# A change to a kernel

A Trainium2 kernel in raw Bass. Each change is traced through the code before it is run; then its result is given, and at the end why.

## The inputs

The reference program's inputs, by name, type and shape:

~~~text
L0_attn_x: float32 [2, 2048, 256]
L0_attn_Wq: float32 [256, 256]
L0_attn_bq: float32 [256]
L0_attn_Wk: float32 [256, 256]
L0_attn_bk: float32 [256]
L0_attn_Wv: float32 [256, 256]
L0_attn_bv: float32 [256]
L0_attn_Wo: float32 [256, 256]
L0_attn_bo: float32 [256]
L0_ffn_wqkv: float32 [2, 256, 1536]
L0_ffn_q_scale: float32 [2, 64]
L0_ffn_k_scale: float32 [2, 64]
L0_ffn_wo: float32 [2, 512, 256]
L0_ffn_ln_g: float32 [2, 256]
L0_ffn_ln_b: float32 [2, 256]
L0_ffn_w1: float32 [2, 256, 1364]
L0_ffn_b1: float32 [2, 1364]
L0_ffn_w2: float32 [2, 682, 256]
L0_ffn_b2: float32 [2, 256]
~~~

## The kernel

This version passes the check below. Parts that the changes do not touch are left out, as marked.

~~~python
from contextlib import ExitStack
import concourse.bass as bass
import numpy as np
from concourse import mybir
F32 = mybir.dt.float32
BF16 = mybir.dt.bfloat16
F32R = mybir.dt.float32r
ACT = mybir.ActivationFunctionType
ALU = mybir.AluOpType
AX = mybir.AxisListType
P = 128
B, T, C = 2, 2048, 256
NT = B * T // P
TB = T // P
H1, D1 = 16, 16
NH = B * H1
NC = C // P
# ... lines 18 to 23 left out
        nc.gpsimd.affine_select(out=ident[:], in_=ident[:], compare_op=ALU.not_equal, fill=1.0,
                                base=0, pattern=[[-1, P]], channel_multiplier=1).then_inc(made, 1)
# ... lines 26 to 30 left out
        self.t, self.skipped, self.turn = t, skipped, turn
        self.tiles = tiles
    def exists(self, d):
        return 0 <= self.t + self.skipped + d < self.tiles
    def layer(self, d):
        return (self.t + self.skipped + d) // NT
    def first(self, d):
        return self.turn is None and (self.t + self.skipped + d) % NT < 2
# ... lines 39 to 41 left out
    def tile(self, d):
        return (self.t + self.skipped + d) % 2 * TB + self.position(d)
    def slot(self, d, n=4):
        return (self.t + d) % n
# ... lines 46 to 58 left out
    def on(self, sem, per_step, when=lambda step: True):
        self.sems[sem.name] = (sem, per_step, when)
        self.fallen[sem.name] = 0
        return sem
    def upto(self, sem, count):
        self.eng.wait_ge(sem, count - self.fallen[sem.name])
    def fall(self, steps):
        for sem, per_step, when in self.sems.values():
# ... lines 67 to 71 left out
    t, skipped = segments[0][0], 0
    for first, steps, turns in segments:
# ... lines 74 to 85 left out
GROUP = 4
QKV_LEAD = 4
def project_phase(nc, ins, x_sb, V1, qk_dram, ident, identb):
    with ExitStack() as ctx:
        sb = lambda n, s, d=F32: ctx.enter_context(nc.sbuf_tensor(n, s, d))
        ps = lambda n, s, d=F32: ctx.enter_context(nc.psum_tensor(n, s, d))
        sem = nc.alloc_semaphore
# ... lines 93 to 100 left out
        stats = sb("stats0", [P, 4, 6])
        mv = sb("mv0", [P, 4, 2])
        rstd = sb("rstd0", [P, 4])
# ... lines 104 to 122 left out
        stats_made, mv_made, var_made, rstd_made, nmr_made = (sem(f"{n}0_made") for n in ("stats", "mv", "var", "rstd", "nmr"))
# ... lines 124 to 133 left out
        exists = lambda v: 0 <= v < NT
# ... lines 135 to 152 left out
        def _(dve):
            for t in steps:
# ... lines 155 to 188 left out
                if exists(t - 2):
                    v = t - 2
                    g, at = v // GROUP, v % GROUP
# ... lines 192 to 253 left out
        def _(act):
# ... lines 255 to 258 left out
            for t in steps:
# ... lines 260 to 272 left out
                if exists(t):
# ... lines 274 to 278 left out
                    nc.scalar.copy(V1[:, b * H1:(b + 1) * H1, t % TB, :], psV[:, s, 0:C].rearrange("p (h d) -> p h d", h=H1)).then_inc(v_copied, 1)
                if exists(t - 2):
                    v = t - 2
                    g, at = v // GROUP, v % GROUP
# ... lines 283 to 285 left out
                    nc.scalar.copy(hiT[:, g % 2, :, at * P:(at + 1) * P], psR[:, v % 2].rearrange("p (c t) -> p c t", c=4)).then_inc(qkT_rounded, 1)
SPLIT_ROWS = 3 * D1
SCORE_ROWS = SPLIT_ROWS + 2
SECOND = P // 2
BLOCKS = T // 512
# ... lines 291 to 294 left out
VW = 32
HALF = 256
LEAD = 5
AHEAD = BLOCKS * (TB + LEAD) - 1
# ... lines 299 to 312 stand in the diff
        nc.gpsimd.affine_select(out=mask_sb[:, keys], in_=mask_sb[:, keys], compare_op=ALU.is_ge, fill=NO_KEY,
# ... lines 314 to 320 stand in the diff
        sem = nc.alloc_semaphore
        q_stack = sb("q_stack", [P, BODY, T], F32R)
        k_stack = sb("k_stack", [P, BODY, T], F32R)
        v_ones = sb("v_ones", [P, BODY, TB, VW])
# ... lines 325 to 337 left out
        for_max_loaded, for_scores_loaded, rows_loaded = ([sem(f"{name}_loaded{slot}") for slot in range(BODY)] for name in ("for_max", "for_scores", "rows"))
# ... lines 339 to 419 left out
        def _(pool):
# ... lines 421 to 430 left out
            def split_max_and_v(r, slot, n):
                pool.wait_ge(maxima_taken, r + 1)
                chain(nc.gpsimd.tensor_copy(m_parts[:, 0:TB].bitcast(F32R), head_max[:, slot]))
                nc.gpsimd.tensor_tensor(out=m_parts[:, TB:2 * TB], in0=head_max[:, slot], in1=m_parts[:, 0:TB], op=ALU.subtract).then_inc(m_parts_made, 1)
                nc.gpsimd.tensor_copy(v_ones[:, slot, :, 0:D1], V1[:, n]).then_inc(v_made, 1)
            def head(r, n, left):
                if left > 1:
                    pool.wait_ge(raw_loaded, 16 * (r + 1))
                    nc.gpsimd.tensor_copy(raw_hi[:], raw[:]).then_inc(raw_rounded, 1)
                    pool.wait_ge(raw_rounded, r + 1)
                    nc.gpsimd.tensor_tensor(out=raw_lo[:], in0=raw[:], in1=raw_hi[:], op=ALU.subtract).then_inc(raw_split, 1)
                if left > 0:
# ... lines 443 to 449 stand in the diff
            def ring_unit():
                if len(ring["last"]) == UNITS:
                    pe.wait_ge(*ring["last"].pop(0))
                ring["item"] += 1
                return (ring["item"] - 1) % UNITS
# ... lines 455 to 457 left out
            def score_for_max(r, tile, block_of_keys, begun=None):
# ... lines 459 to 462 left out
                rows = slice(SECOND, SECOND + SPLIT_ROWS)
# ... lines 464 to 476 left out
            def score(r, s, j):
                item = BLOCKS * (TB * r + s) + j
# ... lines 479 to 510 left out
            def step(r, d, s, left, first=False):
# ... lines 512 to 541 left out
        def _(act):
# ... lines 543 to 546 left out
            def exponentiate(r, s, j):
                item = BLOCKS * (TB * r + s) + j
# ... lines 549 to 569 left out
        def _(dve):
# ... lines 571 to 582 left out
            def write_output(r, n, unit):
                next_item()
                item = aux[:, unit, 0].rearrange("p (c j d) -> p c j d", c=4, j=4)
# ... lines 586 to 608 left out
def output_phase(nc, ins, x_sb, QO, ident, x1_dram, load_weights):
    with ExitStack() as ctx:
        sb = lambda n, s, d=F32: ctx.enter_context(nc.sbuf_tensor(n, s, d))
        ps = lambda n, s, d=F32: ctx.enter_context(nc.psum_tensor(n, s, d))
        sem = nc.alloc_semaphore
# ... lines 614 to 617 left out
        oT = sb("oT2", [P, 4, C])
        y_normed = sb("y_normed", [P, 4, C])
        stats = sb("stats2", [P, 2, 4, 6])
        mv = sb("mv2", [P, 2, 4, 2])
        var_eps = sb("var_eps2", [P, 2, 4])
        minus_half = sb("minus_half2", [P, 1])
        rstd = sb("rstd2", [P, 2, 4])
# ... lines 625 to 630 left out
        stats_made, mv_made, var_made, rstd_made, nmr_made = ([sem(f"{x}2{j}_made") for j in range(2)] for x in ("stats", "mv", "var", "rstd", "nmr"))
# ... lines 632 to 677 left out
        def _(act):
            w = Waiter(act)
            w.on(oT_in_psum, 1), w.on(nmr_made[0], 1), w.on(nmr_made[1], 1)
            def normalise(dst, src, j, s, made):
                nc.scalar.activation(dst, src, ACT.Identity, bias=nmr[:, j, s:s + 1], scale=rstd[:, j, s:s + 1]).then_inc(made, 1)
            for st in walk(w, OUT_SEGMENTS, NT):
# ... lines 684 to 693 left out
                if st.exists(-5):
                    w.upto(nmr_made[1], st.t - 4)
                    normalise(x_sb[:, st.tile(-5), :], x1_sb[:, (st.t - 5) % 2, st.position(-5), :], 1, st.slot(-5), x1_normed)
# ... lines 697 to 728 left out
LAYERS = 2
FIRST, SECOND_OF_PAIR = 0, 1
H2, D2 = 8, 64
INNER = H2 * D2
HID = 682
HW = HID // P
HR = P // 2
HC = HW + 1
# ... lines 737 to 742 left out
PAIR = 2 * P
QKV = "kqv"
PLACES, LAYER_COLUMNS = {}, 0
for _name, _columns in (("k", NC * INNER), ("q", NC * INNER), ("v", NC * INNER), ("wo", INNER // P * C), ("w1", NC * W1_CHUNKS * P), ("w2", HC * C)):
    PLACES[_name] = (LAYER_COLUMNS, _columns)
# ... lines 748 to 764 stand in the diff
def here(step, d, of_pair):
    return step.exists(d) and of_pair in (None, step.tile_of_pair(0))
def hidden_stage(step):
    return -2 if step.tile_of_pair(0) == FIRST else 0
def last_layer(d):
    return lambda step: step.exists(d) and step.layer(d) == LAYERS - 1
def nth_last(step, d):
    before = sum((turns - 1) * steps for first, steps, turns in SEGMENTS if turns and first < NT)
    return step.t + before + d - (LAYERS - 1) * NT
def starts_layer(step, d):
    at = step.t + step.skipped + d
    return at // NT if step.turn is None and at in (0, NT) else None
def item_counts():
    ready, freed, n = {}, {}, {"ready": {"act": 0, "dve": 0}, "freed": {"act": 0, "dve": 0, "pool": 0}}
    t, skipped = SEGMENTS[0][0], 0
    for first, steps, turns in SEGMENTS:
        for _ in range(steps):
            step = Step(t, skipped, None, LAYERS * NT)
# ... lines 783 to 794 left out
class Weights:
    def __init__(self, nc, ctx):
        sb = lambda n, s, d=F32: ctx.enter_context(nc.sbuf_tensor(n, s, d))
        sem = nc.alloc_semaphore
        both = lambda n, s: (sb(f"{n}_hi", s, F32R), sb(f"{n}_lo", s, F32R))
# ... lines 800 to 814 left out
    def load_split(self, sp, split_dram, tiles, loaded, name, l):
        at, n = PLACES[name]
        shape = tiles[0].shape[1:]
        for part, tile in enumerate(tiles):
            source = split_dram[part, :, l * LAYER_COLUMNS + at:l * LAYER_COLUMNS + at + n]
            sp.dma_start(tile.bitcast(F32), source.rearrange("p (k n) -> p k n", k=shape[0])).then_inc(loaded, 16)
    def load_wqkv(self, sp, split_dram, i, l):
        self.load_split(sp, split_dram, [tile[:, i] for tile in self.wqkv], self.wqkv_loaded[i], QKV[i], l)
    def load_wo(self, sp, split_dram, l):
        self.load_split(sp, split_dram, [tile[:] for tile in self.wo], self.wo_loaded, "wo", l)
    def load_w1(self, sp, split_dram, l):
        self.load_split(sp, split_dram, [tile[:] for tile in self.w1], self.w1_loaded, "w1", l)
    def load_w2(self, sp, split_dram, l):
        self.load_split(sp, split_dram, [tile[:] for tile in self.w2], self.w2_loaded, "w2", l)
    def load(self, sp, ins, split_dram):
# ... lines 830 to 833 left out
        self.load_w2(sp, split_dram, 0)
        sp.dma_start(self.cos[:], ins["cos2"].rearrange("(t p) (a d) -> p t a d", p=P, a=2)).then_inc(self.loaded_dve, 16)
        sp.dma_start(self.sin[:], ins["sin2"].rearrange("(t p) (a d) -> p t a d", p=P, a=2)).then_inc(self.loaded_pool, 16)
        for name, tile, loaded in (("qk_scale", self.qk_scale, self.loaded_dve), ("b2", self.b2, self.loaded_pool)):
            sp.dma_start(tile[:], ins[name].partition_broadcast(P)).then_inc(loaded, 16)
# ... lines 839 to 845 stand in the diff
        (wqkv_hi, wqkv_lo), (wo_hi, wo_lo), (w1_hi, w1_lo), (w2_hi, w2_lo) = weights.wqkv, weights.wo, weights.w1, weights.w2
        qks_sb, cos_sb, sin_sb, b2_sb = weights.qk_scale, weights.cos, weights.sin, weights.b2
        lng_sb, lnb_sb, b1_sb, b1_dve = weights.ln_g, weights.ln_b, weights.b1, weights.b1_dve
        def buffers_in(space):
# ... lines 850 to 853 left out
                used[0] += n
                assert used[0] <= space.shape[1]
                names = "abcd"[:len(shape)]
                return view.rearrange(f"p ({' '.join(names)}) -> p {' '.join(names)}", **dict(zip(names, shape)))
# ... lines 858 to 863 stand in the diff
        carry_hi, carry_lo = sb("carry_hi", [P, 4, 1], F32R), sb("carry_lo", [P, 4, 1], F32R)
        squares = in_free(2, INNER)
        qk = in_free(2, INNER)
        qk_cos = in_free(2, INNER)
# ... lines 868 to 875 left out
        qT = sb("qT3", [P, 4, P])
        kT = sb("kT3", [P, 2, 2, 4, P])
# ... lines 878 to 882 left out
        PT = sb("PT3", [P, 4, 2, 2, P])
        oT_hi, oT_lo = sb("oT3_hi", [P, 4, P], F32R), sb("oT3_lo", [P, 4, P], F32R)
        x_mid = in_free(4, C)
        stats = sb("stats3", [P, 2, 6])
        mv = sb("mv3", [P, 2])
        var_eps = sb("var_eps3", [P, 1])
        rstd = sb("rstd3", [P, 1])
# ... lines 890 to 894 left out
        hn = sb("hn3", [P, 2, C])
        hT = sb("hT3", [P, NC, PAIR])
        hT_hi, hT_lo = sb("hT3_hi", [P, NC, PAIR], F32R), sb("hT3_lo", [P, NC, PAIR], F32R)
        act_hi, act_lo = sb("act3_hi", [P, HC, PAIR], F32R), sb("act3_lo", [P, HC, PAIR], F32R)
# ... lines 899 to 904 left out
        by_act, by_dve, by_pool = sem("read_by_act"), sem("read_by_dve"), sem("hidden_split_by_pool")
        ready_sem, freed_sem = {"act": for_act, "dve": for_dve}, {"act": by_act, "dve": by_dve, "pool": by_pool}
        loaded_act, loaded_dve, loaded_pool = weights.loaded_act, weights.loaded_dve, weights.loaded_pool
        wqkv_loaded, wo_loaded, w1_loaded, w2_loaded = weights.wqkv_loaded, weights.wo_loaded, weights.w1_loaded, weights.w2_loaded
# ... lines 909 to 914 stand in the diff
        cos_made, rot_made = sem("cos3_made"), sem("rot3_made")
        max_made, exps_made, rsums_made = sem("max3_made"), sem("exps3_made"), sem("rsums3_made")
        hstats_made, hmv_made, hrstd_made = sem("hstats_made"), sem("hmv_made"), sem("hrstd_made")
        gate_made, hidden_made, hidden_rounded = sem("gate_made"), sem("hidden_made"), sem("hidden_rounded")
        x_b2_made, norm2_floor, var_made = sem("x_b2_made"), sem("norm2_floor_made"), sem("var3_made")
        xT_rounded, oT_rounded, hT_rounded = sem("xT_rounded"), sem("oT_rounded"), sem("hT_rounded")
        fstats_made, fmv_made, fvar_made, frstd_made, fnmr_made = (sem(f"{x}_made") for x in ("fstats", "fmv", "fvar", "frstd", "fnmr"))
        last_x_written, x_normed, x_summed, out_stored = (sem(n) for n in ("last_x_written", "x_normed", "x_summed", "out_stored"))
# ... lines 923 to 925 left out
        of_second = lambda step: step.tile_of_pair(0) == SECOND_OF_PAIR
        def pieces_of(st):
            first = 3 if st.tile_of_pair(0) == FIRST else 0
            return [(p, slice(0, P if p < HW else HR)) for p in range(first, first + 3)]
# ... lines 930 to 947 stand in the diff
                        w.upto(x_summed, n - X1_SLOTS + 1)
                    sp.dma_start(x1_ring[:, slot], x1_dram[:, st.tile(-4)]).then_inc(x1_loaded[slot], 16)
                if last_layer(-5)(st):
                    w.upto(x_summed, nth_last(st, -5) + 1)
                    sp.dma_start(out_tiles[:, st.tile(-5)], x_sb[:, st.tile(-5)]).then_inc(out_stored, 16)
            sp.wait_ge(out_stored, 16 * NT)
        @block.gpsimd
        def _(pool):
            w = Waiter(pool)
            w.on(norm2_made, 2), w.on(hmv_made, 1)
            w.on(norm2_floor, 2), w.on(var_made, 1), w.on(qk_copied, 2)
            w.on(hidden_made, 3), w.on(hidden_rounded, 3)
            w.on(sin_table_made, 1, lambda step: step.exists(2) and step.tile_of_pair(2) == 0)
            w.on(fmv_made, 1, last_layer(-4)), w.on(fvar_made, 1, last_layer(-4)), w.on(x_normed, 1, last_layer(-5))
            for slot in range(X1_SLOTS):
# ... lines 963 to 968 stand in the diff
                by_half = lambda a: a.rearrange("p a (s d) -> p a s d", s=2)
                for table, source, scales, made in ((cos_table, cos_sb, qks_sb, cos_table_made), (sin_table, sin_sb, qks_swapped, sin_table_made)):
                    nc.gpsimd.tensor_tensor(out=by_half(table[:, place]), in0=source[:, position].unsqueeze(2).to_broadcast([P, 2, 2, D2 // 2]),
                                            in1=by_half(scales[:, layer]), op=ALU.mult).then_inc(made, 1)
            pool.wait_ge(scales_made, 2)
            for st in walk(w, SEGMENTS, LAYERS * NT):
                t = st.t
                if st.exists(0):
                    w.upto(hmv_made, t + 1)
                    nc.gpsimd.tensor_scalar(var_eps[:], mv[:, 1:2], EPS, None, ALU.add).then_inc(var_made, 1)
                    w.upto(var_made, t + 1)
                    nc.gpsimd.tensor_tensor(out=rstd[:], in0=var_eps[:], in1=minus_half[:, 0:1], op=ALU.pow).then_inc(hrstd_made, 1)
                    nc.gpsimd.tensor_tensor(out=x_sb[:, st.tile(0), :], in0=x_mid[:, st.slot(0)], in1=b2_sb[:, st.layer(0)], op=ALU.add).then_inc(x_b2_made, 1)
                if st.exists(3):
                    nc.gpsimd.tensor_copy(x_stage[:, st.slot(3, 2)], x_sb[:, st.tile(3), :]).then_inc(x_staged, 1)
# ... lines 984 to 998 left out
                if st.exists(hidden_stage(st)):
                    for j in range(3):
                        piece, rows = pieces_of(st)[j]
# ... lines 1002 to 1004 left out
                        nc.gpsimd.tensor_tensor(out=act_lo[rows, piece], in0=act_full[rows, j], in1=act_hi[rows, piece], op=ALU.subtract).then_inc(by_pool, 1)
                if last_layer(-4)(st):
                    n = nth_last(st, -4)
                    w.upto(fmv_made, n + 1)
                    nc.gpsimd.tensor_scalar(fvar_eps[:], fmv[:, st.slot(-4), 1:2], EPS, None, ALU.add).then_inc(fvar_made, 1)
                    w.upto(fvar_made, n + 1)
                    nc.gpsimd.tensor_tensor(out=frstd[:, st.slot(-4)], in0=fvar_eps[:], in1=minus_half[:, 0:1], op=ALU.pow).then_inc(frstd_made, 1)
                if last_layer(-5)(st):
# ... lines 1013 to 1015 left out
                    nc.gpsimd.tensor_tensor(out=x_tile, in0=x_tile, in1=x1_ring[:, st.slot(-5, X1_SLOTS)], op=ALU.add).then_inc(x_summed, 1)
# ... lines 1017 to 1019 left out
        def _(pe):
            w = Waiter(pe)
            w.on(by_act, len(FREES["act"])), w.on(by_pool, 3)
# ... lines 1023 to 1033 stand in the diff
            def end(instruction, name):
                instruction.then_inc(ready_sem[READY_FOR[name]], 1)
            def project(st, name, out):
                i = QKV.index(name)
                for k in range(NC):
                    for n, (x_part, w_part) in enumerate(((xT_hi, wqkv_hi), (xT_hi, wqkv_lo), (xT_lo, wqkv_hi))):
                        last = nc.tensor.matmul(out[:], x_part[:, st.slot(2, 2), k * P:(k + 1) * P], w_part[:, i, k],
                                                start=(k == 0 and n == 0), stop=(k == NC - 1 and n == 2))
                end(last, name)
            def summands(pieces, begins):
# ... lines 1044 to 1052 stand in the diff
            for st in walk(w, SEGMENTS, LAYERS * NT):
                t = st.t
                if st.exists(1):
                    read("qT", t + 1)
# ... lines 1057 to 1059 left out
                    for both in ((0, 1), (2, 3)):
                        outs = [begin(f"S{j}", t + 1) for j in both]
                        for u in range(2):
                            for j, out in zip(both, outs):
                                h = PAIRS[j][u]
                                rows = slice(h % 2 * D2, (h % 2 + 1) * D2)
                                at = 2 * u * P + blocks[0] * P
                                last = nc.tensor.matmul(out[:, at:at + n_keys].rearrange("p (b k) -> p b k", k=P), qT[rows, h // 2, :],
# ... lines 1068 to 1080 stand in the diff
                    for n, name in enumerate(("k", "q")):
                        if layer_begun is not None:
                            pe.wait_ge(wqkv_loaded[n], 32 * (layer_begun + 1))
                        project(st, name, begin(name, t + 2))
# ... lines 1085 to 1096 left out
                if st.exists(1):
                    for j in range(4):
                        read(f"normed{j // 2}", t + 1)
                        out = begin(f"PT{j}", t + 1)
                        for u in range(2):
                            for kb in st.key_blocks(1):
                                last = nc.tensor.transpose(out[:, (2 * u + kb) * P:(2 * u + kb + 1) * P], probs[:, j, u, kb * P:(kb + 1) * P], ident[:])
                        end(last, f"PT{j}")
                if st.exists(2):
                    if layer_begun is not None:
# ... lines 1107 to 1113 stand in the diff
                            last = nc.tensor.transpose(out[:, k * PAIR + i * P:k * PAIR + (i + 1) * P], hn[:, i, k * P:(k + 1) * P], ident[:])
                    end(last, "hT")
                if st.exists(1):
                    for j in range(4):
# ... lines 1118 to 1164 left out
        @block.scalar
        def _(act):
            w = Waiter(act)
            w.on(for_act, 1, lambda step: sum(r == "act" and here(step, d, of_pair) for _, d, r, _, of_pair in ITEMS)), w.on(max_made, 4)
# ... lines 1169 to 1174 stand in the diff
            for st in walk(w, SEGMENTS, LAYERS * NT):
                t = st.t
                if st.exists(1):
                    for j in range(4):
# ... lines 1179 to 1183 left out
                if st.exists(2):
                    for a, name in ((1, "k"), (0, "q")):
                        src = item(name, t + 2)
                        nc.scalar.copy(qk[:, a], src[:]).then_inc(qk_copied, 1)
                        nc.scalar.activation(squares[:, a], src[:], ACT.Square).then_inc(squares_made, 1)
                if st.exists(1):
                    blocks = slice(st.key_blocks(1)[0], st.key_blocks(1)[-1] + 1)
                    for j in range(4):
                        src = item(f"PT{j}", t + 1).rearrange("p (u b q) -> p u b q", u=2, b=2)
                        nc.scalar.copy(PT[:, j, :, blocks], src[:, :, blocks]).then_inc(by_act, 1)
                if st.exists(2):
                    src = item("v", t + 2)
# ... lines 1196 to 1206 stand in the diff
                if st.exists(hidden_stage(st)):
                    d, layer = hidden_stage(st), st.layer(hidden_stage(st))
                    for j, (piece, _) in enumerate(pieces_of(st)):
                        src = item(f"H{piece}", t + d)
# ... lines 1211 to 1215 left out
                if st.exists(2):
                    src = item("qT", t + 2)
                    nc.scalar.copy(qT[:].rearrange("p c t -> p (c t)"), src[:]).then_inc(by_act, 1)
                    src = item("kT", t + 2)
                    nc.scalar.copy(kT[:, st.slot(2) % 2, st.current(2)].rearrange("p c t -> p (c t)"), src[:]).then_inc(by_act, 1)
                if st.exists(3):
                    src = item("xT", t + 3)
# ... lines 1223 to 1226 left out
                    nc.scalar.copy(xT_hi[:, s, P + 1:], src[:, P:C - 1]).then_inc(xT_rounded, 1)
# ... lines 1228 to 1231 left out
        @block.vector
        def _(dve):
            w = Waiter(dve)
            w.on(for_dve, 1, lambda step: sum(r == "dve" and here(step, d, of_pair) for _, d, r, _, of_pair in ITEMS))
# ... lines 1236 to 1242 stand in the diff
            for l in range(LAYERS):
                nc.vector.tensor_scalar(qks_sb[:, l, 0], qks_sb[:, l, 0], -8.0, None, ALU.mult).then_inc(qscale_made, 1)
            dve.wait_ge(qscale_made, LAYERS)
            nc.vector.tensor_scalar(qks_swapped[:, :, :, 0:D2 // 2], qks_sb[:, :, :, D2 // 2:], -1.0, None, ALU.mult).then_inc(scales_made, 1)
            nc.vector.tensor_copy(qks_swapped[:, :, :, D2 // 2:], qks_sb[:, :, :, 0:D2 // 2]).then_inc(scales_made, 1)
            def item(name, v):
                if READY_FOR[name] == "dve":
                    w.upto(for_dve, ready[name, v])
                return bank(name)
            def mask_and_maximum(st, j):
                src = item(f"S{j}", st.t + 1)
                blocks = st.key_blocks(1)
                n_keys, mask_at = P * len(blocks), P if len(blocks) == 1 or st.current(1) == 0 else 0
                at = blocks[0] * P
# ... lines 1257 to 1261 left out
            def normalise(st, i):
                t = st.t
                both = slice(2 * i, 2 * i + 2)
                w.upto(exps_made, 4 * (t + 1) + 2 * i + 2)
                nc.vector.reciprocal(rsums[:, both], sums[:, both]).then_inc(rsums_made, 1)
                w.upto(rsums_made, 2 * (t + 1) + i + 1)
                blocks = st.key_blocks(1)
                p = probs[:, both, :, blocks[0] * P:(blocks[-1] + 1) * P]
                nc.vector.tensor_tensor(p, p, rsums[:, both].unsqueeze(3).to_broadcast([P, 2, 2, P * len(blocks)]), ALU.mult).then_inc(by_dve, 1)
            def times_cosines(st, n, a, name):
                w.upto(squares_made, 2 * (st.t + 2) + n + 1)
                nc.vector.tensor_tensor(qk_cos[:, a].rearrange("p (h d) -> p h d", d=D2), bank(name)[:].rearrange("p (h d) -> p h d", d=D2),
                                        cos_table[:, st.table(2), a].unsqueeze(1).to_broadcast([P, H2, D2]), ALU.mult).then_inc(by_dve, 1)
            def sum_of_squares(a):
                nc.vector.tensor_reduce(norm2[:, a], squares[:, a].rearrange("p (h d) -> p h d", d=D2), AX.X, ALU.add).then_inc(norm2_made, 1)
            x_pairs = x_sb[:].rearrange("p (b t) c -> p b t c", b=B)
            drained = 0
            for st in walk(w, SEGMENTS, LAYERS * NT):
                t = st.t
                at = None if st.turn is not None else t + st.skipped
                if st.exists(2):
                    w.upto(xT_rounded, t + 3)
                    src, s = bank("xT"), st.slot(2, 2)
                    nc.vector.tensor_copy(xT_lo[:, s, P:P + 1], zero_col[:] if st.first(2) else carry_lo[:, st.slot(0)])
                    nc.vector.tensor_tensor(xT_lo[:, s, 0:P], src[:, 0:P], xT_hi[:, s, 0:P], ALU.subtract)
                    nc.vector.tensor_tensor(carry_lo[:, st.slot(2)], src[:, C - 1:C], carry_hi[:, st.slot(2)], ALU.subtract)
                    nc.vector.tensor_tensor(xT_lo[:, s, P + 1:], src[:, P:C - 1], xT_hi[:, s, P + 1:], ALU.subtract).then_inc(by_dve, 1)
                if st.exists(1):
# ... lines 1290 to 1303 stand in the diff
                        w.upto(cos_table_made, st.pair(2) + 1)
                    times_cosines(st, 0, 1, "k")
                if st.exists(0):
# ... lines 1307 to 1313 stand in the diff
                        dve.drain().then_inc(wqkv_free[0], 1)
                    times_cosines(st, 1, 0, "q")
                    sum_of_squares(0)
# ... lines 1317 to 1324 stand in the diff
                    w.upto(sin_rnorm_made, 4 * (t + 2) + 2)
                    nc.vector.tensor_tensor(qk_rot[:, 0], qk_cos[:, 0], qk_sin[:, 0], ALU.add)
                    nc.vector.tensor_tensor(qk_cos[:, 1], qk_cos[:, 1], qk_sin[:, 1], ALU.add).then_inc(rot_made, 1)
                if last_layer(-4)(st):
# ... lines 1329 to 1332 left out
                    nc.vector.bn_stats(fstats[:, st.slot(-4)], x_sb[:, st.tile(-4), :]).then_inc(fstats_made, 1)
                if last_layer(-5)(st):
                    w.upto(frstd_made, nth_last(st, -5) + 1)
                    nc.vector.scalar_tensor_tensor(fnmr[:, st.slot(-5)], fmv[:, st.slot(-5), 0:1], -1.0, frstd[:, st.slot(-5)], ALU.mult, ALU.mult).then_inc(fnmr_made, 1)
# ... lines 1337 to 1339 left out
                if of_second(st) and st.exists(-3):
                    src = item("F", t - 3)
# ... lines 1342 to 1344 left out
                    if at == NT + 1:
                        dve.drain().then_inc(w2_free, 1)
                if st.exists(2):
                    w.upto(rot_made, t + 3)
                    w.upto(sin_rnorm_made, 4 * (t + 2) + 3)
                    nc.vector.tensor_tensor(qk_rot[:, 1].rearrange("p (h d) -> p h d", d=D2), qk_cos[:, 1].rearrange("p (h d) -> p h d", d=D2),
                                            rnorm[:, st.slot(2, 2), 1].unsqueeze(2).to_broadcast([P, H2, D2]), ALU.mult).then_inc(rotary_done, 1)
                if st.exists(1):
                    w.upto(oT_rounded, t + 2)
                    nc.vector.tensor_tensor(oT_lo[:].rearrange("p c t -> p (c t)"), bank("oT")[:], oT_hi[:].rearrange("p c t -> p (c t)"), ALU.subtract).then_inc(by_dve, 1)
                    if at == NT - 3:
                        dve.drain().then_inc(wqkv_free[2], 1)
                if st.exists(hidden_stage(st)):
                    layer = st.layer(hidden_stage(st))
                    for j, (piece, rows) in enumerate(pieces_of(st)):
                        w.upto(gate_made, 3 * (t - 1) + j + 1)
                        column = piece if piece < HW else 2 * HW
                        nc.vector.scalar_tensor_tensor(act_full[rows, j], bank(f"H{piece}")[rows, 0:PAIR], b1_dve[rows, layer, column:column + 1],
                                                       gate[rows, j], ALU.add, ALU.mult).then_inc(hidden_made, 1)
                    if at == NT:
# ... lines 1365 to 1371 stand in the diff
    with ExitStack() as ctx:
        hold = lambda c, n, s, d=F32: c.enter_context(nc.sbuf_tensor(n, s, d))
        x_sb = hold(ctx, "x_sb", [P, NT, C])
# ... lines 1375 to 1381 stand in the diff
        split_dram = nc.dram_tensor("split_dram", (2, P, PIECES * PIECE), F32).ap()
        with ExitStack() as till_fed:
            QO = hold(till_fed, "QO", [P, NH, TB, D1])
# ... lines 1385 to 1395 stand in the diff
    from concourse.bass_utils import run_bass_kernel_spmd
    i = {k.replace("L0_", ""): np.asarray(v) for k, v in inputs.items()}
    f32 = np.float32
    pos = np.arange(T, dtype=f32)
    inv = (f32(1.0) / f32(10000.0) ** (np.arange(0, D1, 2, dtype=f32) / f32(D1))).astype(f32)
    fr = pos[:, None] * inv[None, :]
    half = np.arange(0, D2, 2, dtype=f32)
    inv2 = (f32(1.0) / f32(10000.0) ** (half / f32(D2))).astype(f32)
    fr2 = pos[:, None] * inv2[None, :]
    base = (half + f32(0.4 * D2)) / f32(1.4 * D2)
# ... lines 1406 to 1441 left out
    ins = {k: nc.dram_tensor("in_" + k, v.shape, mybir.dt.from_np(v.dtype), kind="ExternalInput").ap()
# ... lines 1443 to 1447 left out
~~~

## The check

Each version is built for the chip and then run in the instruction-level simulator with its race detector on. The run must end, and the outputs must be finite and agree with the reference within bounds. A version can fail by a data race, a semaphore race, a deadlock, NaN or inf, wrong values, a read of memory that it has not written, or a refusal by the build. The simulator fills memory that was never written with NaN and refuses most reads of bytes that still belong to an earlier tile.

## Change 1, to the kernel above

~~~diff
--- before.py
+++ after.py
@@ -299,14 +299,8 @@
 LOADS = 6
 ROWS_STEP, OUT_STEP = TB - 3, 3
 PIECES, PIECE = NH - 2, 576
-def mask_and_shift(nc, pool, mask_sb, shift_sb):
-    mask_made, shift_made = nc.alloc_semaphore("mask_made"), nc.alloc_semaphore("shift_made")
-    nc.gpsimd.memset(shift_sb[:], 0.0).then_inc(shift_made, 1)
-    pool.wait_ge(shift_made, 1)
-    nc.gpsimd.affine_select(out=shift_sb[:, 0], in_=shift_sb[:, 0], compare_op=ALU.not_equal, fill=1.0,
-                            base=1, pattern=[[-1, P]], channel_multiplier=1)
-    nc.gpsimd.affine_select(out=shift_sb[:, 1], in_=shift_sb[:, 1], compare_op=ALU.not_equal, fill=1.0,
-                            base=-(P - 1), pattern=[[-1, P]], channel_multiplier=1)
+def local_mask(nc, pool, mask_sb):
+    mask_made = nc.alloc_semaphore("mask_made")
     nc.gpsimd.memset(mask_sb[:], 0.0).then_inc(mask_made, 1)
     pool.wait_ge(mask_made, 1)
     for keys in (slice(0, P), slice(2 * P, 3 * P)):
@@ -314,7 +308,7 @@
                                 base=0, pattern=[[1, P]], channel_multiplier=-1)
     nc.gpsimd.affine_select(out=mask_sb[:, P:2 * P], in_=mask_sb[:, P:2 * P], compare_op=ALU.is_ge, fill=NO_KEY,
                             base=0, pattern=[[-1, P]], channel_multiplier=1)
-def attention_phase(nc, raw_dram, split_dram, qk_dram, rows_dram, QO, V1, mask_sb, shift_sb, ident):
+def attention_phase(nc, raw_dram, split_dram, qk_dram, rows_dram, QO, V1, mask_sb, ident):
     with ExitStack() as ctx:
         sb = lambda n, s, d=F32: ctx.enter_context(nc.sbuf_tensor(n, s, d))
         ps = lambda n, s, d=F32: ctx.enter_context(nc.psum_tensor(n, s, d))
@@ -443,7 +437,7 @@
                     split_max_and_v(r + 1, (r + 1) % BODY, n + 1)
             split_max_and_v(0, 0, 0)
             all_heads(pool, head, ((maxima_taken, 1), (raw_loaded, 16), (raw_rounded, 1)))
-            mask_and_shift(nc, pool, mask_sb, shift_sb)
+            local_mask(nc, pool, mask_sb)
         @block.tensor
         def _(pe):
             ring = dict(item=0, dve=0, act=0, last=[])
@@ -748,17 +742,17 @@
     LAYER_COLUMNS += _columns
 X1_SLOTS = 2
 ITEMS = ([(f"S{j}", 1, "dve", 4 + j, None) for j in range(4)]
-         + [("shift", 0, "dve", 1, None), ("k", 2, "act", 2, None), ("q", 2, "act", 3, None), ("F", -3, "dve", 0, SECOND_OF_PAIR)]
+         + [("k", 2, "act", 2, None), ("q", 2, "act", 3, None), ("F", -3, "dve", 0, SECOND_OF_PAIR)]
          + [(f"PT{j}", 1, "act", 4 + j, None) for j in range(4)]
          + [("v", 2, "act", 2, None), ("hT", 0, "act", 1, SECOND_OF_PAIR), ("oT", 1, "act", 3, None)]
          + [(f"H{j}", 0, "act", 4 + j, SECOND_OF_PAIR) for j in range(3)]
          + [(f"H{3 + j}", -2, "act", 4 + j, FIRST) for j in range(3)]
-         + [("qT", 2, "act", 7, None), ("kT", 2, "act", 4, None), ("xT", 3, "act", 3, None), ("Y", 1, "dve", 1, None)])
+         + [("qT", 2, "act", 7, None), ("kT", 2, "act", 1, None), ("xT", 3, "act", 3, None), ("Y", 1, "dve", 2, None)])
 READY_FOR = {name: r for name, _, r, _, _ in ITEMS}
 BANK_OF = {name: b for name, _, _, b, _ in ITEMS}
 FREES = {"act": [(f"S{j}", 1, None) for j in range(4)] + [(f"PT{j}", 1, None) for j in range(4)] + [("v", 2, None), ("qT", 2, None), ("kT", 2, None)],
-         "dve": [("xT", 2, None), ("normed0", 1, None), ("normed1", 1, None), ("k", 2, None), ("shift", 0, None), ("q", 2, None),
-                 ("hT", 0, SECOND_OF_PAIR), ("F", -3, SECOND_OF_PAIR), ("oT", 1, None), ("Y", 1, None)],
+         "dve": [("xT", 2, None), ("normed0", 1, None), ("normed1", 1, None), ("k", 2, None), ("hn", 0, None), ("q", 2, None),
+                 ("hT", 0, SECOND_OF_PAIR), ("F", -3, SECOND_OF_PAIR), ("oT", 1, None)],
          "pool": [(f"H{j}", 0, SECOND_OF_PAIR) for j in range(3)] + [(f"H{3 + j}", -2, FIRST) for j in range(3)]}
 FREED_BY = {name: r for r, names in FREES.items() for name, _, _ in names}
 SEGMENTS = ((-3, 6, 0), (3, UNROLL, 6), (27, 10, 0), (37, UNROLL, 6), (61, 8, 0))
@@ -839,7 +833,7 @@
         for name, tile, loaded in (("ln_g", self.ln_g, self.loaded_act), ("ln_b", self.ln_b, self.loaded_act),
                                    ("b1", self.b1, self.loaded_act), ("b1", self.b1_dve, self.loaded_dve)):
             sp.dma_start(tile[:], ins[name]).then_inc(loaded, 16)
-def feed_forward_phase(nc, weights, split_dram, x_sb, free_space, x1_dram, out, mask_sb, shift_sb, ident):
+def feed_forward_phase(nc, weights, split_dram, x_sb, free_space, x1_dram, out, mask_sb, ident):
     with ExitStack() as ctx:
         sb = lambda n, s, d=F32: ctx.enter_context(nc.sbuf_tensor(n, s, d))
         sem = nc.alloc_semaphore
@@ -858,6 +852,8 @@
             return take
         in_free = buffers_in(free_space)
         zero_col = sb("zero_col", [P, 1])
+        zero_row = sb("zero_row", [1, P])
+        x_up = sb("x_up", [P, P])
         minus_half = sb("minus_half3", [P, H2])
         x_stage = in_free(2, C)
         xT_hi, xT_lo = sb("xT3_hi", [P, 2, 2 * P], F32R), sb("xT3_lo", [P, 2, 2 * P], F32R)
@@ -909,6 +905,7 @@
         wqkv_free = [sem(f"wqkv2_free{a}") for a in range(3)]
         wo_free, w1_free, w2_free = (sem(f"{n}_free") for n in ("wo2", "w1", "w2"))
         zero_made, half_made, qscale_made = (sem(f"{x}3_made") for x in ("zero", "half", "qscale"))
+        x_mid_made, up_arrived, rest_zeroed = sem("x_mid_made"), sem("up_arrived"), sem("rest_zeroed")
         x_staged, rotary_done = sem("x_staged"), sem("rotary_done")
         squares_made, norm2_made, sin_rnorm_made = sem("squares_made"), sem("norm2_made"), sem("sin_rnorm_made")
         qk_copied, scales_made, cos_table_made, sin_table_made = (sem(n) for n in ("qk3_copied", "scales_made", "cos_table_made", "sin_table_made"))
@@ -930,18 +927,32 @@
         block = ctx.enter_context(nc.Block())
         @block.sync
         def _(sp):
-            for i in range(3):
-                sp.wait_ge(wqkv_free[i], 1)
-                weights.load_wqkv(sp, split_dram, i, 1)
-            sp.wait_ge(wo_free, 1)
-            weights.load_wo(sp, split_dram, 1)
-            sp.wait_ge(w1_free, 1)
-            weights.load_w1(sp, split_dram, 1)
-            sp.wait_ge(w2_free, 1)
-            weights.load_w2(sp, split_dram, 1)
             w = Waiter(sp)
-            w.on(x_summed, 1, last_layer(-5))
+            w.on(x_summed, 1, last_layer(-5)), w.on(x_mid_made, 1, lambda step: step.exists(1))
+            sp.wait_ge(zero_made, 2)
             for st in walk(w, SEGMENTS, LAYERS * NT):
+                at = None if st.turn is not None else st.t + st.skipped
+                if at == NT - 3:
+                    for i in range(2):
+                        sp.wait_ge(wqkv_free[i], 1)
+                        weights.load_wqkv(sp, split_dram, i, 1)
+                if st.exists(1):
+                    w.upto(x_mid_made, st.t + 2)
+                    sp.dma_start(x_up[1:P], x_mid[0:P - 1, st.slot(1), P:C]).then_inc(up_arrived, 16)
+                    above = zero_row[:] if st.first(1) else x_mid[P - 1:P, st.slot(-1), P:C]
+                    sp.dma_start(x_up[0:1], above).then_inc(up_arrived, 16)
+                if at == NT - 3:
+                    sp.wait_ge(wqkv_free[2], 1)
+                    weights.load_wqkv(sp, split_dram, 2, 1)
+                if at == NT - 2:
+                    sp.wait_ge(wo_free, 1)
+                    weights.load_wo(sp, split_dram, 1)
+                if at == NT:
+                    sp.wait_ge(w1_free, 1)
+                    weights.load_w1(sp, split_dram, 1)
+                if at == NT + 1:
+                    sp.wait_ge(w2_free, 1)
+                    weights.load_w2(sp, split_dram, 1)
                 if last_layer(-4)(st):
                     n, slot = nth_last(st, -4), st.slot(-4, X1_SLOTS)
                     if n >= X1_SLOTS:
@@ -963,6 +974,7 @@
                 w.on(x1_loaded[slot], 16, lambda step, slot=slot: last_layer(-5)(step) and step.slot(-5, X1_SLOTS) == slot)
             nc.gpsimd.memset(minus_half[:], -0.5).then_inc(half_made, 1)
             nc.gpsimd.memset(zero_col[:], 0.0).then_inc(zero_made, 1)
+            nc.gpsimd.memset(zero_row[:], 0.0).then_inc(zero_made, 1)
             pool.wait_ge(half_made, 1)
             pool.wait_ge(loaded_pool, 16 * 2)
             def rotary_tables(place, layer, position):
@@ -1023,11 +1035,12 @@
             w.on(by_dve, 1, lambda step: sum(here(step, d, of_pair) for _, d, of_pair in FREES["dve"]))
             w.on(x_staged, 1), w.on(rotary_done, 1)
             last_in_bank = {}
+            pe.wait_ge(rest_zeroed, 2)
             def read(name, v):
                 w.upto(freed_sem[FREED_BY[name]], freed[name, v])
             def begin(name, v):
                 before = last_in_bank.get(BANK_OF[name])
-                if before:
+                if before and before[0] != "Y":
                     read(*before)
                 last_in_bank[BANK_OF[name]] = (name, v)
                 return bank(name)
@@ -1044,9 +1057,8 @@
                 out = bank("F")
                 for i in range(2):
                     for p in pieces:
-                        rows = slice(0, P if p < HW else HR)
                         for n, (a_part, w_part) in enumerate(((act_hi, w2_hi), (act_hi, w2_lo), (act_lo, w2_hi))):
-                            last = nc.tensor.matmul(out[:, i * C:(i + 1) * C], a_part[rows, p, i * P:(i + 1) * P], w_part[rows, p],
+                            last = nc.tensor.matmul(out[:, i * C:(i + 1) * C], a_part[:, p, i * P:(i + 1) * P], w_part[:, p],
                                                     start=(begins and i == 0 and p == pieces[0] and n == 0),
                                                     stop=(not begins and i == 1 and p == pieces[-1] and n == 2), skip_group_check=True)
                 return last
@@ -1068,13 +1080,6 @@
                                                         kT[rows, st.slot(1) % 2, blocks[0]:blocks[-1] + 1, h // 2, :], start=True, stop=True)
                                 if u == 1:
                                     end(last, f"S{j}")
-                if st.exists(0):
-                    read("Y", t)
-                    out = begin("shift", t)
-                    last = nc.tensor.matmul(out[:, 0:P], shift_sb[:, 0], x_mid[:, st.slot(0), P:C], start=True, stop=st.first(0))
-                    if not st.first(0):
-                        last = nc.tensor.matmul(out[:, 0:P], shift_sb[:, 1], x_mid[:, st.slot(-2), P:C], start=False, stop=True)
-                    end(last, "shift")
                 layer_begun = starts_layer(st, 2)
                 if st.exists(2):
                     read("xT", t + 2)
@@ -1107,7 +1112,7 @@
                         pe.wait_ge(wqkv_loaded[2], 32 * (layer_begun + 1))
                     project(st, "v", begin("v", t + 2))
                 if st.exists(0) and st.tile_of_pair(0) == SECOND_OF_PAIR:
-                    read("shift", t)
+                    read("hn", t)
                     out = begin("hT", t)
                     for k in range(NC):
                         for i in range(2):
@@ -1169,6 +1174,8 @@
             w.on(fnmr_made, 1, last_layer(-5))
             act.wait_ge(loaded_act, 48)
             act.wait_ge(zero_made, 1)
+            for part in (act_hi, act_lo):
+                nc.scalar.copy(part[HR:P, HW], zero_col[HR:P].to_broadcast([P - HR, PAIR])).then_inc(rest_zeroed, 1)
             def item(name, v):
                 w.upto(for_act, ready[name, v])
                 return bank(name)
@@ -1196,11 +1203,11 @@
                     nc.scalar.copy(v_sb[:, st.slot(2)], src[:]).then_inc(by_act, 1)
                 if st.exists(0) and of_second(st):
                     src = item("hT", t)
-                    for out in (hT, hT_hi):
-                        for k in range(NC):
+                    for k in range(NC):
+                        for out in (hT, hT_hi):
                             last = nc.scalar.activation(out[:, k], src[:, k * PAIR:(k + 1) * PAIR], ACT.Identity,
                                                         bias=lnb_sb[:, st.layer(0), k:k + 1], scale=lng_sb[:, st.layer(0), k:k + 1])
-                    last.then_inc(hT_rounded, 1)
+                        last.then_inc(hT_rounded, 1)
                 if st.exists(1):
                     src = item("oT", t + 1)
                     nc.scalar.copy(oT_hi[:].rearrange("p c t -> p (c t)"), src[:]).then_inc(oT_rounded, 1)
@@ -1236,7 +1243,7 @@
             for s_, n in ((squares_made, 2), (sin_rnorm_made, 4), (gate_made, 3), (hrstd_made, 1), (x_b2_made, 1), (hstats_made, 1),
                           (cos_made, 1), (rot_made, 1), (exps_made, 4), (rsums_made, 2), (xT_rounded, 1), (oT_rounded, 1)):
                 w.on(s_, n)
-            w.on(hT_rounded, 1, of_second)
+            w.on(hT_rounded, NC, of_second), w.on(up_arrived, 32, lambda step: step.exists(0))
             w.on(fstats_made, 1, last_layer(-4)), w.on(frstd_made, 1, last_layer(-5))
             w.on(cos_table_made, 1, lambda step: step.exists(2) and step.tile_of_pair(2) == 0)
             dve.wait_ge(loaded_dve, 48)
@@ -1290,14 +1297,16 @@
                     w.upto(sin_rnorm_made, 4 * (t + 1) + 4)
                     for j in range(4):
                         mask_and_maximum(st, j)
+                if st.exists(1):
+                    normalise(st, 0)
                 if st.exists(0):
-                    mid, up = x_mid[:, st.slot(0)], item("shift", t)
+                    mid = x_mid[:, st.slot(0)]
+                    w.upto(up_arrived, 32 * (t + 1))
                     nc.vector.bn_stats(stats[:, 0], mid[:, 0:P])
-                    nc.vector.bn_stats(stats[:, 1], up[:, 0:P]).then_inc(hstats_made, 1)
+                    nc.vector.bn_stats(stats[:, 1], x_up[:]).then_inc(hstats_made, 1)
                     w.upto(hstats_made, t + 1)
                     nc.vector.bn_aggr(mv[:], stats[:]).then_inc(hmv_made, 1)
                 if st.exists(1):
-                    normalise(st, 0)
                     normalise(st, 1)
                 if st.exists(2):
                     if st.tile_of_pair(2) == 0:
@@ -1307,7 +1316,7 @@
                     half = hn[:, st.tile_of_pair(0)]
                     w.upto(hrstd_made, t + 1)
                     nc.vector.tensor_scalar(half[:, 0:P], mid[:, 0:P], mv[:, 0:1], rstd[:], ALU.subtract, ALU.mult)
-                    nc.vector.tensor_scalar(half[:, P:C], up[:, 0:P], mv[:, 0:1], rstd[:], ALU.subtract, ALU.mult).then_inc(by_dve, 1)
+                    nc.vector.tensor_scalar(half[:, P:C], x_up[:], mv[:, 0:1], rstd[:], ALU.subtract, ALU.mult).then_inc(by_dve, 1)
                 if st.exists(2):
                     sum_of_squares(1)
                     if at == NT - 3:
@@ -1317,8 +1326,10 @@
                     if at == NT - 3:
                         dve.drain().then_inc(wqkv_free[1], 1)
                 if st.exists(0) and of_second(st):
-                    w.upto(hT_rounded, (t + 1) // 2)
-                    nc.vector.tensor_tensor(hT_lo[:], hT[:], hT_hi[:], ALU.subtract).then_inc(by_dve, 1)
+                    for k in range(NC):
+                        w.upto(hT_rounded, NC * ((t + 1) // 2 - 1) + k + 1)
+                        last = nc.vector.tensor_tensor(hT_lo[:, k], hT[:, k], hT_hi[:, k], ALU.subtract)
+                    last.then_inc(by_dve, 1)
                 if st.exists(2):
                     dve.drain().then_inc(cos_made, 1)
                     w.upto(cos_made, t + 3)
@@ -1365,7 +1376,7 @@
                         dve.drain().then_inc(w1_free, 1)
                 if st.exists(1):
                     src = item("Y", t + 1)
-                    nc.vector.tensor_tensor(x_mid[:, st.slot(1)], src[:, 0:C], x_sb[:, st.tile(1), :], ALU.add).then_inc(by_dve, 1)
+                    nc.vector.tensor_tensor(x_mid[:, st.slot(1)], src[:, 0:C], x_sb[:, st.tile(1), :], ALU.add).then_inc(x_mid_made, 1)
                     if at == NT - 2:
                         dve.drain().then_inc(wo_free, 1)
 def program(nc, ins, out):
@@ -1375,7 +1386,6 @@
         ident = hold(ctx, "ident", [P, P])
         identb = hold(ctx, "identb", [P, P], BF16)
         mask_sb = hold(ctx, "mask_sb", [P, 3 * P])
-        shift_sb = hold(ctx, "shift_sb", [P, 2, P])
         x1_dram = nc.dram_tensor("x1_dram", (P, NT, C), F32).ap()
         qk_dram = nc.dram_tensor("qk_dram", (2, 2, NH, D1, T), F32).ap()
         rows_dram = nc.dram_tensor("rows_dram", (NH, 2, T), F32).ap()
@@ -1385,11 +1395,11 @@
             with ExitStack() as heads:
                 V1 = hold(heads, "V1", [P, NH, TB, D1])
                 project_phase(nc, ins, x_sb, V1, qk_dram, ident, identb)
-                attention_phase(nc, ins["ff_weights"], split_dram, qk_dram, rows_dram, QO, V1, mask_sb, shift_sb, ident)
+                attention_phase(nc, ins["ff_weights"], split_dram, qk_dram, rows_dram, QO, V1, mask_sb, ident)
             weights = Weights(nc, till_fed)
             output_phase(nc, ins, x_sb, QO, ident, x1_dram, lambda sp: weights.load(sp, ins, split_dram))
             free_space = QO[:].rearrange("p n t d -> p (n t d)")
-            feed_forward_phase(nc, weights, split_dram, x_sb, free_space, x1_dram, out, mask_sb, shift_sb, ident)
+            feed_forward_phase(nc, weights, split_dram, x_sb, free_space, x1_dram, out, mask_sb, ident)
 def kernel(**inputs):
     import numpy as np
     import concourse.bacc as bacc
~~~

### Trace

1. Hunks in order.
- `mask_and_shift` becomes `local_mask`: `shift_sb` and `shift_made` go.
- ITEMS and BANK_OF: "shift" leaves bank 1, kT moves from bank 4 to 1, Y from 1 to 2. FREES["dve"]: "hn" replaces "shift", "Y" goes.
- New `zero_row`, `x_up`; semaphores `x_mid_made`, `up_arrived`, `rest_zeroed`.
- SP: weight reloads move into the walk, with two x_up DMAs per step.
- Pool: a second `zero_made` increment.
- PE: waits `rest_zeroed`, `begin` skips reading Y, `summands` takes all 128 rows, the shift matmuls go, hT reads "hn".
- ACT: zeroes `act_hi/act_lo[HR:P, HW]`; `hT_rounded` rises NC times per pair.
- DVE: `normalise(st, 0)` moves earlier, stats use `x_up`, hT_lo goes by k, Y's add increments `x_mid_made`.

2. Space: `x_up` and `zero_row` take 512 B per partition each, and `shift_sb` gave up 2*128*4 = 1024 B. Net growth is zero.

3. Do the DVE free counts still match program order? The list is xT, normed0, normed1, k, hn, q, hT, F, oT. The code increments `by_dve` at xT_lo, normalise 0, normalise 1, `times_cosines` for k, `half[:, P:C]`, q, hT_lo, F, oT_lo. The stats between the normalises touch only `hstats_made` and `hmv_made`. The counts match, and "hn" is never a `begin` name, so its missing bank does not matter.

4. Is x_up right? It needs partition p to hold partition p-1's upper half of tile t+1. `x_up[1:P]` takes `x_mid[0:P-1, st.slot(1), P:C]`; row 0 takes partition 127 of slot(-1), tile t-1, since tiles alternate between sequences. At t = -1 and 0, and 31 and 32, `first(1)` holds and `zero_row` is used. Steps 31 and 32 lie in the unlooped segment 27..36. At t = 1, slot(-1) is 0, tile 0, for tile 2. These sources equal the old shift matrices, which used slot(0) and slot(-2) one step later.

5. Counts: DVE makes x_mid tile 0 at step -1, value 1, and SP waits t+2 = 1. Two DMAs then add 32, and DVE at step 0 waits 32*(0+1). At t = 10 SP waits 12 logically, and DVE at step 11 waits 384. The last SP transfer is at t = 62, waiting 64, and DVE at step 63 waits 2048 logically. In loops both are reduced by the registered 1 and 32 per step. Could a partial completion meet the wait? Transfers for tile t+2 are issued only after x_mid of tile t+2, which DVE makes after passing its wait for tile t+1. Only two DMAs share the semaphore in flight and the full 32 is awaited, which is what the Trainium skill's DMA page requires.

6. WAR on the single `x_up`: step t's last reader is the `half[:, P:C]` tensor_scalar, earlier on DVE than the x_mid add of that step. The Vector queue is strict FIFO, so the increment on the next add covers the reader before it (that the add starts after the held pipeline is assumed); its increment precedes SP's `w.upto(x_mid_made, st.t + 2)`. RAW on x_mid by DVE itself: `w.upto(up_arrived, ...)` stands before both bn_stats, and those DMAs followed `x_mid_made`. Slot(-1) is rewritten at step t+2, after DVE's step t+1 wait confirms the DMAs ended.

7. Does skipping Y expose bank 2? Bank 2 runs k, v, Y. At step t+1, `begin("k")` does not read Y. Before it stands `read("xT", ...)`, met only by DVE's xT_lo of step t+1, issued after the Y add of step t. At t = 62 neither k nor v exists, so Y(63) follows Y(62) directly. `read(f"normed{j // 2}", t + 1)` precedes it and is met by step 62's normalise, after step 61's Y read. Both orders hold.

8. Bank 1 holds hT and kT. kT at odd steps reads hT through `by_dve`, after hT_lo. hT reads the previous kT through ACT's free. kT after kT reads its predecessor. Bank 4's S0 now follows H0 or H3, freed by pool after `hidden_made` and `hidden_rounded`, as S1 and S2 already do.

9. hT by k: at t = 1, k = 0 waits 1 and k = 1 waits 2; at t = 3 it is 3 and 4. ACT writes hT[k] and then hT_hi[k], and the second carries the increment. The final wait for k = 1 also covers all four transposes' reads of hn, so DVE's next hn write at t+1 is ordered.

10. The full-row product for piece 5: rows 64..127 of both activation parts are zeroed by ACT after `act.wait_ge(zero_made, 1)`, and PE waits 2. Later uses printed for that piece index `rows`, 0:64. Is `zero_made >= 1` ambiguous with two increments? zero_col comes first on Pool, each Q7 is FIFO, and completion needs every core, so the first increment belongs to zero_col. SP waits 2. The weight rows are loaded by `load_split` over all P partitions. The host padding is left out; any finite value times zero is zero.

11. Can SP block the chain? At at = 29 it waits `wqkv_free[0]` and `[1]`, drained in DVE step 29 before Y. DVE step 29 needs x_up of tile 29, issued at SP step 28. `wqkv_free[2]` comes after oT in the same step, before x_mid, so it is already due. At 30, wo: the drain follows x_mid, and PE needs it for Y of tile 32 at step 31. At 32, w1_free drains before Y; layer 1's first H is at step 33. At 33, w2: F is drained before Y, but SP now loads w2 only after x_mid of step 33. Does PE need layer 1's w2 before that Y? The call sites of `summands` are left out. F of pair 32/33 completes at step 35, and its H0 to H2 only appear at 33, so the first printed need is not before Y(34).

12. Later SP waits on `x_summed` for tile t-5 need Pool's step t, which needs DVE's step t. DVE step t+1 needs only the x_up DMAs issued before those waits. No cycle closes.

13. Operands: the SBUF-to-SBUF DMAs step partitions in dim 0 only. ACT's broadcast copy starts at partition 64 on both sides. Matmuls now contract 128 rows from partition 0. The removed `read("Y", t)` guarded x_mid for PE, which no longer reads it.

14. No fault is found. The riskiest new access is the reused `x_up`, closed by `w.upto(x_mid_made, st.t + 2)` and `w.upto(up_arrived, 32 * (t + 1))`; second is w2's later load, whose consumer is unprinted. The forecast is that the version passes.

Verdict before the run: it passes the check (chance of passing: 84 in 100).

### Result

The version passed the check. It also gave the right result on a Trainium2 chip.

## Why change 1 passed

A near version failed with a data race:

~~~text
RaceCondition: Serialization hazard (Pool instruction with Q7 core 0 reading SBUF partitions 64-79 then Pool instruction with Q7 core 4 reading SBUF partitions 64-79): the earlier instruction is Pool instruction #437 and engine Pool is only synchronized with Pool instructions through #434 when the current instruction issues; two Q7 cores both reading, or both writing, the same 16 SBUF partitions at the same time can corrupt data and hang the Pool engine (seen on trn2 hardware). Make the Pool engine wait for the earlier instruction's completion before it issues the current one.
Earlier instruction:
[cut]
~~~

From that version to this one:

~~~diff
--- before.py
+++ after.py
@@ -977,7 +977,4 @@
             nc.gpsimd.memset(zero_row[:], 0.0).then_inc(zero_made, 1)
             pool.wait_ge(half_made, 1)
-            pool.wait_ge(zero_made, 1)
-            for part in (act_hi, act_lo):
-                nc.gpsimd.tensor_copy(part[HR:P, HW], zero_col[HR:P].to_broadcast([P - HR, PAIR])).then_inc(rest_zeroed, 1)
             pool.wait_ge(loaded_pool, 16 * 2)
             def rotary_tables(place, layer, position):
@@ -1178,4 +1175,6 @@
             act.wait_ge(loaded_act, 48)
             act.wait_ge(zero_made, 1)
+            for part in (act_hi, act_lo):
+                nc.scalar.copy(part[HR:P, HW], zero_col[HR:P].to_broadcast([P - HR, PAIR])).then_inc(rest_zeroed, 1)
             def item(name, v):
                 w.upto(for_act, ready[name, v])
@@ -1303,6 +1302,6 @@
                 if st.exists(0):
                     mid = x_mid[:, st.slot(0)]
+                    w.upto(up_arrived, 32 * (t + 1))
                     nc.vector.bn_stats(stats[:, 0], mid[:, 0:P])
-                    w.upto(up_arrived, 32 * (t + 1))
                     nc.vector.bn_stats(stats[:, 1], x_up[:]).then_inc(hstats_made, 1)
                     w.upto(hstats_made, t + 1)
~~~

The easiest place to break is the zeroing of `act_hi` and `act_lo` at partitions 64..127, because `HR` is 64. Here ACT does it: `nc.scalar.copy(part[HR:P, HW], ...)`.

The near version used `nc.gpsimd.tensor_copy` with the same operands. Pool's cores are counted from an operand's start partition, so core 0 reads 64-79 of `zero_col[HR:P]`. In a later Pool instruction starting at partition 0, core 4 reads 64-79. The message gives exactly these two ranges and says Pool was synchronized only through #434 while #437 could still run. Among the printed Pool instructions only the two copies read from partition 64 on, so #437 is one of them. The cut text does not name the later one. `rotary_tables` is only defined before the walk, so the next Pool compute instruction in the printed order is the `x_stage` `tensor_copy` of the first step. `pool.wait_ge(loaded_pool, 16 * 2)` waits for loads and `pool.wait_ge(scales_made, 2)` for DVE, neither for the copies.

The deciding rule is the message's: two Q7 cores must not both read, or both write, the same 16 partitions at once. The GPSIMD page supports the ground for it: consecutive Pool instructions are no barrier between cores.

Moving the copies to ACT removes the offset Pool operands. `act.wait_ge(zero_made, 1)` orders the source, and `pe.wait_ge(rest_zeroed, 2)` orders PE's full-row reads. The reused `x_up` is held by the full `up_arrived` wait before the reads and by `x_mid_made` before the next DMAs.

The trace in hindsight. The forecast was right. Steps 5, 6 and 10 decided it: full DMA counts, reuse of `x_up`, and zeroed rows behind PE's wait. The Pool core overlap was never examined; step 13 notes only that ACT's copy starts at partition 64.

Step 5's totals 64 and 2048 count absolute steps and lean on the left-out `walk`, as `st.t` excludes `skipped`. Step 6's "starts after the held pipeline" is an assumption, and step 10's padding and step 11's need for w2 rested on left-out lines. The passing runs settle that the w2 load deadlocks nothing there and that the outputs agree; they do not prove step 6's reason.

To carry over. When a change places a partition-offset operand on Pool, map its cores from that start partition and check that a wait on its completion or an explicit drain stands before the next Pool instruction in which a different core makes the same kind of access (both reading, or both writing) to the same 16 partitions.
